# Attention key-pass on the tensor engine: mask addition in 64-row halves, with the row-max score jobs interleaved into each half step

A Trainium2 kernel in raw Bass, reviewed for correctness before it was run.

## The reference

~~~python
import numpy as np
import jax
import jax.numpy as jnp
def _softmax(x, axis=-1):
    return jax.nn.softmax(x, axis=axis)
def _gelu(x):
    return jax.nn.gelu(x, approximate=True)
def _silu(x):
    return jax.nn.silu(x)
def _sigmoid(x):
    return jax.nn.sigmoid(x)
def _layernorm(x, axis=-1, eps=1e-05):
    m = jnp.mean(x, axis=axis, keepdims=True)
    v = jnp.var(x, axis=axis, keepdims=True)
    return (x - m) / jnp.sqrt(v + eps)
def _scatter_add(tgt, idx, src, axis=0):
    return tgt.at[idx].add(src)
def _segment_sum(src, seg, n):
    return jax.ops.segment_sum(src, seg, n)
kernel_name = 'mk_adj_seq_d2_adj_r2_86c053'
def setup_inputs(seed: int=0):
    np.random.seed(seed)
    _w = jnp.asarray
    def _rec_inputs():
        import jax
        import jax.numpy as jnp
        _gk = jax.random.key(seed)
        x = -0.000929 + 1 * jax.random.normal(jax.random.fold_in(_gk, 1), (4096, 128), jnp.float32)
        _w = (1.0 + jnp.arange(4096, dtype=jnp.float32)) ** (-0.5)
        _w = _w / _w.mean()
        _pij = jnp.clip(0.00390625 * _w[:, None] * _w[None, :], 0.0, 1.0)
        _a = jax.random.uniform(jax.random.fold_in(_gk, 2), (4096, 4096)) < _pij
        _a = jnp.logical_or(_a, jnp.eye(4096, dtype=bool))
        adj = _a.astype(jnp.int32)
        return (x, adj)
    x, adj = _rec_inputs()
    def _L0_gnn_setup():
        import jax, jax.numpy as jnp
        import numpy as np
        DIM = 128
        HEADS = 8
        DIM_FF = 512
        N = 2048
        HEAD_DIM = DIM // HEADS
        SCALE = HEAD_DIM ** (-0.5)
        def layer_norm(x, gamma, beta, eps=1e-05):
            mu = jnp.mean(x, axis=-1, keepdims=True)
            var = jnp.var(x, axis=-1, keepdims=True)
            return (x - mu) * jax.lax.rsqrt(var + eps) * gamma + beta
        key = jax.random.key(seed)
        ks = jax.random.split(key, 8)
        x = jax.random.normal(ks[0], (N, DIM), dtype=jnp.float32)
        adj = jax.random.randint(ks[1], (N, N), 0, 2, dtype=jnp.int32)
        adj = adj.at[jnp.arange(N), jnp.arange(N)].set(1)
        s = 1.0 / np.sqrt(DIM)
        w_qkv = jax.random.normal(ks[2], (DIM, 3 * DIM), dtype=jnp.float32) * s
        w_proj = jax.random.normal(ks[3], (DIM, DIM), dtype=jnp.float32) * s
        b_proj = jnp.zeros((DIM,), jnp.float32)
        w1 = jax.random.normal(ks[4], (DIM, DIM_FF), dtype=jnp.float32) * s
        b1 = jnp.zeros((DIM_FF,), jnp.float32)
        w2 = jax.random.normal(ks[5], (DIM_FF, DIM), dtype=jnp.float32) / np.sqrt(DIM_FF)
        b2 = jnp.zeros((DIM,), jnp.float32)
        g1 = jnp.ones((DIM,), jnp.float32)
        be1 = jnp.zeros((DIM,), jnp.float32)
        g2 = jnp.ones((DIM,), jnp.float32)
        be2 = jnp.zeros((DIM,), jnp.float32)
        return {'x': x, 'adj': adj, 'w_qkv': w_qkv, 'w_proj': w_proj, 'b_proj': b_proj, 'w1': w1, 'b1': b1, 'w2': w2, 'b2': b2, 'g1': g1, 'be1': be1, 'g2': g2, 'be2': be2}
    _L0_gnn_all = _L0_gnn_setup()
    _L0_gnn_in = {k: v for k, v in _L0_gnn_all.items() if k in ('w_qkv', 'w_proj', 'b_proj', 'w1', 'b1', 'w2', 'b2', 'g1', 'be1', 'g2', 'be2')}
    del _L0_gnn_all
    def _L1_gnn_setup():
        import jax, jax.numpy as jnp
        import numpy as np
        DIM = 128
        HEADS = 8
        DIM_FF = 512
        N = 2048
        HEAD_DIM = DIM // HEADS
        SCALE = HEAD_DIM ** (-0.5)
        def layer_norm(x, gamma, beta, eps=1e-05):
            mu = jnp.mean(x, axis=-1, keepdims=True)
            var = jnp.var(x, axis=-1, keepdims=True)
            return (x - mu) * jax.lax.rsqrt(var + eps) * gamma + beta
        key = jax.random.key(seed)
        ks = jax.random.split(key, 8)
        x = jax.random.normal(ks[0], (N, DIM), dtype=jnp.float32)
        adj = jax.random.randint(ks[1], (N, N), 0, 2, dtype=jnp.int32)
        adj = adj.at[jnp.arange(N), jnp.arange(N)].set(1)
        s = 1.0 / np.sqrt(DIM)
        w_qkv = jax.random.normal(ks[2], (DIM, 3 * DIM), dtype=jnp.float32) * s
        w_proj = jax.random.normal(ks[3], (DIM, DIM), dtype=jnp.float32) * s
        b_proj = jnp.zeros((DIM,), jnp.float32)
        w1 = jax.random.normal(ks[4], (DIM, DIM_FF), dtype=jnp.float32) * s
        b1 = jnp.zeros((DIM_FF,), jnp.float32)
        w2 = jax.random.normal(ks[5], (DIM_FF, DIM), dtype=jnp.float32) / np.sqrt(DIM_FF)
        b2 = jnp.zeros((DIM,), jnp.float32)
        g1 = jnp.ones((DIM,), jnp.float32)
        be1 = jnp.zeros((DIM,), jnp.float32)
        g2 = jnp.ones((DIM,), jnp.float32)
        be2 = jnp.zeros((DIM,), jnp.float32)
        return {'x': x, 'adj': adj, 'w_qkv': w_qkv, 'w_proj': w_proj, 'b_proj': b_proj, 'w1': w1, 'b1': b1, 'w2': w2, 'b2': b2, 'g1': g1, 'be1': be1, 'g2': g2, 'be2': be2}
    _L1_gnn_all = _L1_gnn_setup()
    _L1_gnn_in = {k: v for k, v in _L1_gnn_all.items() if k in ('w_qkv', 'w_proj', 'b_proj', 'w1', 'b1', 'w2', 'b2', 'g1', 'be1', 'g2', 'be2')}
    del _L1_gnn_all
    return {'x': x, 'adj': adj, 'L0_gnn_w_qkv': _L0_gnn_in['w_qkv'], 'L0_gnn_w_proj': _L0_gnn_in['w_proj'], 'L0_gnn_b_proj': _L0_gnn_in['b_proj'], 'L0_gnn_w1': _L0_gnn_in['w1'], 'L0_gnn_b1': _L0_gnn_in['b1'], 'L0_gnn_w2': _L0_gnn_in['w2'], 'L0_gnn_b2': _L0_gnn_in['b2'], 'L0_gnn_g1': _L0_gnn_in['g1'], 'L0_gnn_be1': _L0_gnn_in['be1'], 'L0_gnn_g2': _L0_gnn_in['g2'], 'L0_gnn_be2': _L0_gnn_in['be2'], 'L1_gnn_w_qkv': _L1_gnn_in['w_qkv'], 'L1_gnn_w_proj': _L1_gnn_in['w_proj'], 'L1_gnn_b_proj': _L1_gnn_in['b_proj'], 'L1_gnn_w1': _L1_gnn_in['w1'], 'L1_gnn_b1': _L1_gnn_in['b1'], 'L1_gnn_w2': _L1_gnn_in['w2'], 'L1_gnn_b2': _L1_gnn_in['b2'], 'L1_gnn_g1': _L1_gnn_in['g1'], 'L1_gnn_be1': _L1_gnn_in['be1'], 'L1_gnn_g2': _L1_gnn_in['g2'], 'L1_gnn_be2': _L1_gnn_in['be2']}
def reference(x, adj, L0_gnn_w_qkv, L0_gnn_w_proj, L0_gnn_b_proj, L0_gnn_w1, L0_gnn_b1, L0_gnn_w2, L0_gnn_b2, L0_gnn_g1, L0_gnn_be1, L0_gnn_g2, L0_gnn_be2, L1_gnn_w_qkv, L1_gnn_w_proj, L1_gnn_b_proj, L1_gnn_w1, L1_gnn_b1, L1_gnn_w2, L1_gnn_b2, L1_gnn_g1, L1_gnn_be1, L1_gnn_g2, L1_gnn_be2):
    import jax
    import jax.numpy as jnp
    def _L0_gnn_ref(x, adj, w_qkv, w_proj, b_proj, w1, b1, w2, b2, g1, be1, g2, be2):
        import jax, jax.numpy as jnp
        import numpy as np
        DIM = 128
        HEADS = 8
        DIM_FF = 512
        N = 2048
        HEAD_DIM = DIM // HEADS
        SCALE = HEAD_DIM ** (-0.5)
        def layer_norm(x, gamma, beta, eps=1e-05):
            mu = jnp.mean(x, axis=-1, keepdims=True)
            var = jnp.var(x, axis=-1, keepdims=True)
            return (x - mu) * jax.lax.rsqrt(var + eps) * gamma + beta
        n = x.shape[0]
        qkv = layer_norm(x, g1, be1) @ w_qkv
        qkv = qkv.reshape(n, 3, HEADS, HEAD_DIM)
        q, k, v = (qkv[:, 0], qkv[:, 1], qkv[:, 2])
        scores = jnp.einsum('nhd,mhd->hnm', q, k) * SCALE
        mask = (adj != 0)[None, :, :]
        scores = jnp.where(mask, scores, -jnp.inf)
        attn = jax.nn.softmax(scores, axis=-1)
        out = jnp.einsum('hnm,mhd->nhd', attn, v).reshape(n, DIM)
        x = x + out @ w_proj + b_proj
        h2 = layer_norm(x, g2, be2)
        ff = jax.nn.gelu(h2 @ w1 + b1) @ w2 + b2
        return x + ff
    def _L1_gnn_ref(x, adj, w_qkv, w_proj, b_proj, w1, b1, w2, b2, g1, be1, g2, be2):
        import jax, jax.numpy as jnp
        import numpy as np
        DIM = 128
        HEADS = 8
        DIM_FF = 512
        N = 2048
        HEAD_DIM = DIM // HEADS
        SCALE = HEAD_DIM ** (-0.5)
        def layer_norm(x, gamma, beta, eps=1e-05):
            mu = jnp.mean(x, axis=-1, keepdims=True)
            var = jnp.var(x, axis=-1, keepdims=True)
            return (x - mu) * jax.lax.rsqrt(var + eps) * gamma + beta
        n = x.shape[0]
        qkv = layer_norm(x, g1, be1) @ w_qkv
        qkv = qkv.reshape(n, 3, HEADS, HEAD_DIM)
        q, k, v = (qkv[:, 0], qkv[:, 1], qkv[:, 2])
        scores = jnp.einsum('nhd,mhd->hnm', q, k) * SCALE
        mask = (adj != 0)[None, :, :]
        scores = jnp.where(mask, scores, -jnp.inf)
        attn = jax.nn.softmax(scores, axis=-1)
        out = jnp.einsum('hnm,mhd->nhd', attn, v).reshape(n, DIM)
        x = x + out @ w_proj + b_proj
        h2 = layer_norm(x, g2, be2)
        ff = jax.nn.gelu(h2 @ w1 + b1) @ w2 + b2
        return x + ff
    x = _L0_gnn_ref(x, adj, L0_gnn_w_qkv, L0_gnn_w_proj, L0_gnn_b_proj, L0_gnn_w1, L0_gnn_b1, L0_gnn_w2, L0_gnn_b2, L0_gnn_g1, L0_gnn_be1, L0_gnn_g2, L0_gnn_be2)
    x = _L1_gnn_ref(x, adj, L1_gnn_w_qkv, L1_gnn_w_proj, L1_gnn_b_proj, L1_gnn_w1, L1_gnn_b1, L1_gnn_w2, L1_gnn_b2, L1_gnn_g1, L1_gnn_be1, L1_gnn_g2, L1_gnn_be2)
    return x
_drawn_inputs = setup_inputs
def setup_inputs(seed=0):
    import zlib
    import numpy as np
    out = dict(_drawn_inputs(seed))
    spreads = {'L0_gnn_b_proj': (0.0, 0.1),
     'L0_gnn_b1': (0.0, 0.1),
     'L0_gnn_b2': (0.0, 0.1),
     'L0_gnn_g1': (1.0, 0.2),
     'L0_gnn_be1': (0.0, 0.1),
     'L0_gnn_g2': (1.0, 0.2),
     'L0_gnn_be2': (0.0, 0.1),
     'L1_gnn_b_proj': (0.0, 0.1),
     'L1_gnn_b1': (0.0, 0.1),
     'L1_gnn_b2': (0.0, 0.1),
     'L1_gnn_g1': (1.0, 0.2),
     'L1_gnn_be1': (0.0, 0.1),
     'L1_gnn_g2': (1.0, 0.2),
     'L1_gnn_be2': (0.0, 0.1)}
    factors = {}
    for name, (base, spread) in spreads.items():
        noise = np.random.default_rng([zlib.crc32(name.encode()), seed]).standard_normal(out[name].shape)
        drawn = base * np.exp(spread * noise) if base else spread * noise
        out[name] = jnp.asarray(drawn.astype(out[name].dtype))
    for name, factor in factors.items():
        out[name] = (out[name] * factor).astype(out[name].dtype)
    return out
~~~

## The kernel before

This version passed the check below.

~~~python
from contextlib import ExitStack
import concourse.bass as bass
from concourse import mybir
ALU = mybir.AluOpType
ACT = mybir.ActivationFunctionType
AXIS = mybir.AxisListType
F32 = mybir.dt.float32
F32R = mybir.dt.float32r
BF16 = mybir.dt.bfloat16
I32 = mybir.dt.int32
U32 = mybir.dt.uint32
P = 128
N = 4096
HEADS, HD = 8, 16
PAIRS = HEADS // 2
FF = 512
LAYERS = 2
EPS = 1e-5
SCALE = HD ** -0.5
MASKED = -(2.0 ** 100)
LOWEST = -3e38
TILE = 512
NB = N // TILE
NS = TILE // P
MT = N // P
CHUNK = 1024
NC = N // CHUNK
KROWS = 3 * HD
BROWS = KROWS + 2
VW = HD + 1
A_BANKS = 3
P_SLOTS = 3
Q_SLOTS = 3
T_SLOTS = 4
LEAD = 16
JOBS, JOB_AT = [], {}
for _nb in range(NB):
    for _u in range(NS * 8 * HEADS):
        if _nb > 0 and _u == 4:
            for _p in range(PAIRS):
                JOB_AT["turn", _nb - 1, _p] = len(JOBS)
                JOBS.append(("turn", _nb - 1, _p, 0, 0))
        _q, _mb, _h = _u // (8 * HEADS), _u // HEADS % 8, _u % HEADS
        JOB_AT["score", _nb, _q, _mb, _h] = len(JOBS)
        JOBS.append(("score", _nb, _q, _mb, _h))
for _p in range(PAIRS):
    JOB_AT["turn", NB - 1, _p] = len(JOBS)
    JOBS.append(("turn", NB - 1, _p, 0, 0))
NJ = len(JOBS)
FIRST_JOBS = NS * 8 * HEADS + PAIRS + LEAD
STEPS = NB * 2 * MT
def jobs_before(t):
    nb, r = t // (2 * MT), t % (2 * MT)
    return min(FIRST_JOBS + nb * (NS * 8 * HEADS + PAIRS) + 4 * r + min(r, PAIRS), NJ)
def step_of_job(j):
    return (j - FIRST_JOBS) * 2 * MT / (NS * 8 * HEADS + PAIRS)
def chunk_jobs(nb, q, c):
    return JOB_AT["score", nb, q, 2 * c, 0], JOB_AT["score", nb, q, 2 * c + 1, HEADS - 1]
C_QK, C_V, C_PROJ, C_W1, C_W2 = 0, 1024, 1152, 1280, 1792
C_BP, C_B2, C_G1, C_BE1, C_G2, C_BE2, C_B1 = 2304, 2432, 2560, 2561, 2562, 2563, 2564
WCOLS = 2568
S_Q, S_K, S_ONES = 0, 1, 2
def gnn_kernel(nc, x, adj, adj_t, weights, signs, ident, ident_f, out):
    ctx = ExitStack()
    with ctx:
        def sb(name, shape, dt):
            return ctx.enter_context(nc.sbuf_tensor(name, shape, dt))
        def sem(name):
            return ctx.enter_context(nc.semaphore(name))
        q_dram = nc.dram_tensor("q_dram", (NB, P, PAIRS, TILE), F32, kind="Internal").ap()
        o_dram = nc.dram_tensor("attn_dram", (NB, P, 2, TILE), F32, kind="Internal").ap()
        idb = sb("idb", [P, P], BF16)
        idf = sb("idf", [P, P], F32)
        sgn = sb("sgn", [P, 4], F32)
        minus_half = sb("minus_half", [P, NS], F32)
        wts = sb("wts", [P, WCOLS], F32)
        k_t = sb("k_t", [P, PAIRS, N], F32R)
        q_t = sb("q_t", [P, Q_SLOTS, PAIRS, TILE], F32R)
        v_sb = sb("v_sb", [P, MT, HEADS * VW + 16], F32)
        adj_in = sb("adj_in", [P, 2, CHUNK], I32)
        adjt_in = sb("adjt_in", [P, T_SLOTS, TILE], I32)
        mask_n = sb("mask_n", [P, 2, CHUNK], BF16)
        spill = sb("spill", [P, A_BANKS, TILE], BF16)
        pmax = sb("pmax", [P, 2, NS * HEADS, 8], F32)
        neg = sb("neg", [P, NS * HEADS], F32)
        neg_hi = sb("neg_hi", [P, NS * HEADS], F32)
        stage = sb("stage", [P, NS * PAIRS, P], F32)
        o_sb = sb("o_sb", [P, 2, TILE], F32)
        arena = sb("arena", [P, P_SLOTS * 4 * TILE + MT * TILE // 2], F32)
        p_buf = arena[:, 0:P_SLOTS * 4 * TILE].rearrange("p (s j c) -> p s j c", s=P_SLOTS, j=4)
        mask_t = arena[:, P_SLOTS * 4 * TILE:].bitcast(BF16).rearrange("p (s c) -> p s c", s=MT)
        at = [0]
        def carve(cols):
            a = arena[:, at[0]:at[0] + cols]
            at[0] += cols
            return a
        xt = carve(2 * NS * P).rearrange("p (s t c) -> p s t c", s=2, t=NS)
        xn = carve(2 * NS * P).rearrange("p (s t c) -> p s t c", s=2, t=NS)
        xn_t = carve(2 * TILE).rearrange("p (s c) -> p s c", s=2)
        stats = carve(NS * 6).rearrange("p (t c) -> p t c", t=NS)
        mv = carve(2 * NS * 2).rearrange("p (s t c) -> p s t c", s=2, t=NS)
        ve = carve(NS)
        rstd = carve(2 * NS).rearrange("p (s t) -> p s t", s=2)
        shared = at[0]
        t1 = carve(4 * TILE).rearrange("p (s c) -> p s c", s=4)
        q_out = carve(2 * PAIRS * TILE).rearrange("p (s i c) -> p s i c", s=2, i=PAIRS)
        at[0] = shared
        o_in = carve(2 * TILE).rearrange("p (a c) -> p a c", a=2)
        rsum = carve(NS * HEADS)
        attn = carve(NS * P)
        attn_t = carve(TILE)
        x2 = carve(NS * P)
        x2_b = carve(NS * P)
        x3 = carve(NS * P)
        g_t = carve(4 * TILE).rearrange("p (f c) -> p f c", f=4)
        PS = ctx.enter_context(nc.psum_tensor("PS", [P, 8, TILE], F32))
        ps_b, ps_o, ps_a = PS[:, 0:4, :], PS[:, 4, :], PS[:, 5:8, :]
        loaded, w_here, x_copied, set_up, phase_end = (
            sem("loaded"), sem("w_here"), sem("x_copied"), sem("set_up"), sem("phase_end"))
        x_loaded = [sem("x_loaded_0"), sem("x_loaded_1")]
        var_ready, rstd_ready = sem("var_ready"), sem("rstd_ready")
        xn_ready, xn_turned, xn_kept = sem("xn_ready"), sem("xn_turned"), sem("xn_kept")
        qk_ready, t1_ready, qk_kept, v_ready, v_kept = (
            sem("qk_ready"), sem("t1_ready"), sem("qk_kept"), sem("v_ready"), sem("v_kept"))
        q_stored = [sem("q_stored_0"), sem("q_stored_1")]
        q_loaded = [sem(f"q_loaded_{i}") for i in range(Q_SLOTS)]
        adj_loaded, adjt_loaded = [sem("adj_loaded_0"), sem("adj_loaded_1")], [
            sem(f"adjt_loaded_{i}") for i in range(T_SLOTS)]
        n_clamped, n_made, t_clamped, t_made = sem("n_clamped"), sem("n_made"), sem("t_clamped"), sem("t_made")
        a_scored, a_done, neg_ready = sem("a_scored"), sem("a_done"), sem("neg_ready")
        b_scored, b_exped, pv_done, o_kept = sem("b_scored"), sem("b_exped"), sem("pv_done"), sem("o_kept")
        o_stored = [sem("o_stored_0"), sem("o_stored_1")]
        o_loaded, o_turned, attn_ready = sem("o_loaded"), sem("o_turned"), sem("attn_ready")
        attn_turned, attn_kept, proj_ready = sem("attn_turned"), sem("attn_kept"), sem("proj_ready")
        hid_ready, gelu_done, ff_ready, x3_ready, out_stored = (
            sem("hid_ready"), sem("gelu_done"), sem("ff_ready"), sem("x3_ready"), sem("out_stored"))
        def phase_barrier(eng, n):
            eng.drain().then_inc(phase_end, 1)
            eng.wait_ge(phase_end, 5 * n)
        def mask_order(ahead_n, ahead_t):
            order = []
            for nb in range(NB):
                for q in range(NS):
                    for c in range(NC):
                        order.append((step_of_job(chunk_jobs(nb, q, c)[0]) - ahead_n, "n", (nb * NS + q) * NC + c))
                for s in range(MT):
                    order.append((nb * 2 * MT + s - ahead_t, "t", nb * MT + s))
            return sorted(order)
        NCH, NTT = NB * NS * NC, NB * MT
        block = ctx.enter_context(nc.Block())
        @block.sync
        def _(sp):
            sp.dma_start(out.rearrange("(a b) c -> a (b c)", a=P), x.rearrange("(a b) c -> a (b c)", a=P)).then_inc(x_copied, 16)
            def x_rows(g):
                return out[g * TILE:(g + 1) * TILE, :].rearrange("(t p) c -> p t c", p=P)
            def load_n(L, i):
                sub, c = i // NC, i % NC
                gi = L * NCH + i
                if gi >= 2:
                    sp.wait_ge(n_made, gi - 1)
                sp.dma_start(adj_in[:, gi % 2, :], adj[sub * P:(sub + 1) * P, c * CHUNK:(c + 1) * CHUNK]).then_inc(adj_loaded[gi % 2], 16)
            def load_t(L, i):
                nb, s = i // MT, i % MT
                gi = L * NTT + i
                if gi >= T_SLOTS:
                    sp.wait_ge(t_made, gi - T_SLOTS + 1)
                sp.dma_start(adjt_in[:, gi % T_SLOTS, :],
                             adj_t[s * P:(s + 1) * P, nb * TILE:(nb + 1) * TILE]).then_inc(adjt_loaded[gi % T_SLOTS], 16)
            def load_q(L, nb):
                if nb >= Q_SLOTS:
                    sp.wait_ge(b_scored, L * 2 * STEPS + (nb - Q_SLOTS + 1) * 4 * MT)
                slot = (L * NB + nb) % Q_SLOTS
                sp.dma_start(q_t[:, slot].rearrange("p i c -> p (i c)").bitcast(F32),
                             q_dram[nb].rearrange("p i c -> p (i c)")).then_inc(q_loaded[slot], 16)
            def store_o(L, i):
                gi = L * 2 * NB + i
                sp.wait_ge(o_kept, gi + 1)
                sp.dma_start(o_dram[i // 2, :, i % 2, :], o_sb[:, gi % 2, :]).then_inc(o_stored[gi % 2], 16)
            for L in range(LAYERS):
                if L > 0:
                    sp.wait_ge(ff_ready, L * NB)
                sp.dma_start(wts[:], weights[L]).then_inc(w_here, 16)
                if L == 0:
                    sp.wait_ge(x_copied, 16)
                for g in range(NB + 2):
                    gi, gx = L * NB + g, 2 * L * NB + g
                    if g < NB:
                        if gx >= 2:
                            sp.wait_ge(xn_ready, gx - 1)
                        sp.dma_start(xt[:, gx % 2], x_rows(g)).then_inc(x_loaded[gx % 2], 16)
                    if g >= 2:
                        sp.wait_ge(qk_kept, (gi - 2) * 2 * PAIRS + PAIRS)
                        sp.dma_start(q_dram[g - 2].rearrange("p i c -> p (i c)"),
                                     q_out[:, g % 2].rearrange("p i c -> p (i c)")).then_inc(q_stored[g % 2], 16)
                sp.wait_ge(q_stored[0], (L + 1) * NB // 2 * 16)
                sp.wait_ge(q_stored[1], (L + 1) * NB // 2 * 16)
                phase_barrier(sp, 3 * L + 1)
                order = [(step - 4, kind, i) for step, kind, i in mask_order(5, 6)]
                for nb in range(NB):
                    order.append((step_of_job(JOB_AT["score", nb, 0, 0, 0]) - 12, "q", nb))
                for i in range(2 * NB):
                    order.append(((i + 1) * MT + 3, "o", i))
                for _, kind, i in sorted(order):
                    if kind == "n":
                        load_n(L, i)
                    if kind == "t":
                        load_t(L, i)
                    if kind == "q":
                        load_q(L, i)
                    if kind == "o":
                        store_o(L, i)
                sp.wait_ge(o_stored[0], (L + 1) * NB * 16)
                sp.wait_ge(o_stored[1], (L + 1) * NB * 16)
                phase_barrier(sp, 3 * L + 2)
                for g in range(NB + 1):
                    gi, gx = L * NB + g, (2 * L + 1) * NB + g
                    if g < NB:
                        if gi >= 1:
                            sp.wait_ge(o_turned, gi)
                        sp.dma_start(o_in, o_dram[g]).then_inc(o_loaded, 16)
                        sp.wait_ge(xn_ready, gx - 1)
                        if g >= 1:
                            sp.wait_ge(x3_ready, gi - 1)
                        sp.dma_start(xt[:, gx % 2], x_rows(g)).then_inc(x_loaded[gx % 2], 16)
                    if g >= 1:
                        sp.wait_ge(x3_ready, gi)
                        sp.dma_start(x_rows(g - 1), x3.rearrange("p (t c) -> p t c", t=NS)).then_inc(out_stored, 16)
                sp.wait_ge(out_stored, (L + 1) * NB * 16)
                phase_barrier(sp, 3 * L + 3)
        @block.tensor
        def _(pe):
            pe.wait_ge(set_up, 2)
            def turn_normed(gx):
                pe.wait_ge(xn_ready, gx + 1)
                if gx >= 2:
                    pe.wait_ge(xn_kept, gx - 1)
                for t in range(NS):
                    mm = pe.transpose(PS[:, gx % 2, t * P:(t + 1) * P], xn[:, gx % 2, t, :], idf[:])
                mm.then_inc(xn_turned, 1)
            def project_group(gi, gx):
                pe.wait_ge(xn_kept, gx + 1)
                for i in range(2 * PAIRS):
                    k = gi * 2 * PAIRS + i
                    if k >= 4:
                        pe.wait_ge(qk_kept, k - 3)
                    pe.matmul(PS[:, 2 + i % 4, :], wts[:, C_QK + i * P:C_QK + (i + 1) * P], xn_t[:, gx % 2, :],
                              start=True, stop=True).then_inc(qk_ready, 1)
                if gi >= 2:
                    pe.wait_ge(v_kept, gi - 1)
                for t in range(NS):
                    mm = pe.matmul(PS[:, 6 + gi % 2, t * P:(t + 1) * P], xn_t[:, gx % 2, t * P:(t + 1) * P],
                                   wts[:, C_V:C_PROJ], start=True, stop=True)
                mm.then_inc(v_ready, 1)
            def project(L):
                turn_normed(2 * L * NB)
                for g in range(NB):
                    gi, gx = L * NB + g, 2 * L * NB + g
                    if g + 1 < NB:
                        turn_normed(gx + 1)
                    project_group(gi, gx)
            def a_job(L, j):
                kind, nb, q, mb, h = JOBS[j]
                base = L * NJ
                bank = ps_a[:, j % A_BANKS, :]
                if j >= A_BANKS:
                    pe.wait_ge(a_done, base + j - A_BANKS + 1)
                if kind == "score":
                    if q == 0 and mb == 0 and h == 0:
                        pe.wait_ge(q_loaded[(L * NB + nb) % Q_SLOTS], ((L * NB + nb) // Q_SLOTS + 1) * 16)
                    pair, r0 = h // 2, 64 * (h % 2)
                    pe.matmul(bank, q_t[r0:r0 + KROWS, (L * NB + nb) % Q_SLOTS, pair, q * P:(q + 1) * P],
                              k_t[r0:r0 + KROWS, pair, mb * TILE:(mb + 1) * TILE], start=True, stop=True).then_inc(a_scored, 1)
                else:
                    pair = q
                    if pair == 0:
                        pe.wait_ge(neg_ready, L * NB + nb + 1)
                    for t in range(NS):
                        mm = pe.transpose(bank[:, t * P:(t + 1) * P], stage[:, t * PAIRS + pair, :], idf[:])
                    mm.then_inc(a_scored, 1)
            def gather_v(L, t):
                quad, s = t // MT % 2, t % MT
                pe.wait_ge(b_exped, L * 2 * STEPS + 2 * t + 2)
                if s == 0:
                    done = L * 2 * NB + t // MT
                    if done > 0:
                        pe.wait_ge(o_kept, done)
                for j in range(4):
                    h = 4 * quad + j
                    mm = pe.matmul(ps_o[32 * j:32 * j + 32, :], v_sb[:, s, h * VW:h * VW + 32],
                                   p_buf[:, t % P_SLOTS, j, :], start=s == 0, stop=s == MT - 1, skip_group_check=True)
                mm.then_inc(pv_done, 1)
            def b_step(L, t):
                nb, quad, s = t // (2 * MT), t // MT % 2, t % MT
                jobs = range(jobs_before(t), jobs_before(t + 1))
                for half in range(2):
                    pair = 2 * quad + half
                    k = 2 * t + half
                    if k >= 2:
                        pe.wait_ge(b_exped, L * 2 * STEPS + k - 1)
                    if s == 0:
                        pe.wait_ge(a_done, L * NJ + JOB_AT["turn", nb, pair] + 1)
                    for hh in range(2):
                        r0 = 64 * hh
                        pe.matmul(ps_b[:, 2 * half + hh, :], k_t[r0:r0 + BROWS, pair, s * P:(s + 1) * P],
                                  q_t[r0:r0 + BROWS, (L * NB + nb) % Q_SLOTS, pair, :], start=True, stop=False)
                pe.wait_ge(t_made, L * NTT + nb * MT + s + 1)
                for half in range(2):
                    for hh in range(2):
                        mm = pe.matmul(ps_b[:, 2 * half + hh, :], idb[:], mask_t[:, s, :], start=False, stop=True)
                    mm.then_inc(b_scored, 1)
                if t > 0:
                    gather_v(L, t - 1)
                for j in jobs:
                    a_job(L, j)
            def attend(L):
                for j in range(FIRST_JOBS):
                    a_job(L, j)
                for t in range(STEPS):
                    b_step(L, t)
                gather_v(L, STEPS - 1)
            def turn_o(gi):
                pe.wait_ge(o_loaded, (gi + 1) * 16)
                if gi > 0:
                    pe.wait_ge(attn_kept, gi)
                    pe.wait_ge(x3_ready, gi - 1 if gi > 1 else 0)
                for t in range(NS):
                    for half in range(2):
                        i = 2 * t + half
                        mm = pe.transpose(PS[:, 1 + i // 4, (i % 4) * P:(i % 4 + 1) * P],
                                          o_in[:, half, t * P:(t + 1) * P], idf[:])
                mm.then_inc(o_turned, 1)
            def turn_attn(gi):
                pe.wait_ge(attn_ready, gi + 1)
                for t in range(NS):
                    mm = pe.transpose(PS[:, 1, t * P:(t + 1) * P], attn[:, t * P:(t + 1) * P], idf[:])
                mm.then_inc(attn_turned, 1)
            def project_attn(gi):
                pe.wait_ge(attn_kept, gi + 1)
                for t in range(NS):
                    mm = pe.matmul(PS[:, 2, t * P:(t + 1) * P], attn_t[:, t * P:(t + 1) * P],
                                   wts[:, C_PROJ:C_W1], start=True, stop=True)
                mm.then_inc(proj_ready, 1)
            def turn_normed_2(gx):
                pe.wait_ge(xn_ready, gx + 1)
                pe.wait_ge(xn_kept, gx)
                for t in range(NS):
                    mm = pe.transpose(PS[:, 0, t * P:(t + 1) * P], xn[:, gx % 2, t, :], idf[:])
                mm.then_inc(xn_turned, 1)
            def hidden(gi, gx, f):
                if f == 0:
                    pe.wait_ge(xn_kept, gx + 1)
                if gi > 0:
                    pe.wait_ge(gelu_done, gi * 4 - 3 + f)
                pe.matmul(PS[:, 4 + f, :], wts[:, C_W1 + f * P:C_W1 + (f + 1) * P], xn_t[:, gx % 2, :],
                          start=True, stop=True).then_inc(hid_ready, 1)
            def second_layer(gi):
                pe.wait_ge(gelu_done, gi * 4 + 4)
                if gi > 0:
                    pe.wait_ge(x3_ready, gi)
                for t in range(NS):
                    for f in range(4):
                        mm = pe.matmul(PS[:, 3, t * P:(t + 1) * P], g_t[:, f, t * P:(t + 1) * P],
                                       wts[:, C_W2 + f * P:C_W2 + (f + 1) * P], start=f == 0, stop=f == 3)
                mm.then_inc(ff_ready, 1)
            def feed_forward(L):
                turn_o(L * NB)
                turn_attn(L * NB)
                project_attn(L * NB)
                for g in range(NB):
                    gi, gx = L * NB + g, (2 * L + 1) * NB + g
                    turn_normed_2(gx)
                    if g + 1 < NB:
                        turn_o(gi + 1)
                    for f in range(3):
                        hidden(gi, gx, f)
                    if g + 1 < NB:
                        turn_attn(gi + 1)
                    hidden(gi, gx, 3)
                    if g + 1 < NB:
                        project_attn(gi + 1)
                    second_layer(gi)
            for L in range(LAYERS):
                pe.wait_ge(w_here, 16 * (L + 1))
                project(L)
                phase_barrier(pe, 3 * L + 1)
                attend(L)
                phase_barrier(pe, 3 * L + 2)
                feed_forward(L)
                phase_barrier(pe, 3 * L + 3)
        @block.scalar
        def _(act):
            act.dma_start(idb[:], ident).then_inc(loaded, 16)
            act.dma_start(idf[:], ident_f).then_inc(loaded, 16)
            act.dma_start(sgn[:], signs).then_inc(loaded, 16)
            act.wait_ge(loaded, 48)
            act.drain().then_inc(set_up, 1)
            def keep_normed(gx, bank, scale_col, bias_col):
                act.wait_ge(xn_turned, gx + 1)
                nc.scalar.activation(xn_t[:, gx % 2, :], PS[:, bank, :], ACT.Identity, bias=wts[:, bias_col:bias_col + 1],
                                     scale=wts[:, scale_col:scale_col + 1]).then_inc(xn_kept, 1)
            def round_qk(gi):
                for i in range(2 * PAIRS):
                    k = gi * 2 * PAIRS + i
                    act.wait_ge(qk_ready, k + 1)
                    if k >= 4:
                        act.wait_ge(qk_kept, k - 3)
                    dst = t1[:, i % 4, :].bitcast(F32R)
                    if i < PAIRS:
                        nc.scalar.activation(dst, PS[:, 2 + i % 4, :], ACT.Copy).then_inc(t1_ready, 1)
                    else:
                        nc.scalar.activation(dst, PS[:, 2 + i % 4, :], ACT.Identity, bias=sgn[:, S_ONES:S_ONES + 1],
                                             scale=1.0).then_inc(t1_ready, 1)
            def keep_v(gi, g):
                act.wait_ge(v_ready, gi + 1)
                nc.scalar.activation(
                    v_sb[:, g * NS:(g + 1) * NS, 0:HEADS * VW].rearrange("p t (h d) -> p t h d", d=VW)[:, :, :, 0:HD],
                    PS[:, 6 + gi % 2, :].rearrange("p (t h d) -> p t h d", t=NS, d=HD), ACT.Copy).then_inc(v_kept, 1)
            def project(L):
                keep_normed(2 * L * NB, 0, C_G1, C_BE1)
                for g in range(NB):
                    gi, gx = L * NB + g, 2 * L * NB + g
                    if g + 1 < NB:
                        if g >= 1:
                            act.wait_ge(v_ready, gi)
                        keep_normed(gx + 1, (gx + 1) % 2, C_G1, C_BE1)
                    round_qk(gi)
                    keep_v(gi, g)
            def exp_pair(L, t, half):
                k = L * 2 * STEPS + 2 * t + half
                act.wait_ge(b_scored, k + 1)
                if half == 0 and t >= P_SLOTS:
                    act.wait_ge(pv_done, L * STEPS + t - P_SLOTS + 1)
                nc.scalar.activation(p_buf[:, t % P_SLOTS, 2 * half:2 * half + 2, :], ps_b[:, 2 * half:2 * half + 2, :],
                                     ACT.Exp, scale=SCALE).then_inc(b_exped, 1)
            def keep_o(L, i):
                gi = L * 2 * NB + i
                act.wait_ge(pv_done, L * STEPS + (i + 1) * MT)
                if gi >= 2:
                    act.wait_ge(o_stored[gi % 2], gi // 2 * 16)
                nc.scalar.copy(o_sb[:, gi % 2, :], ps_o[:, :]).then_inc(o_kept, 1)
            def attend(L):
                for t in range(STEPS):
                    exp_pair(L, t, 0)
                    if t > 1 and t % MT == 1:
                        keep_o(L, t // MT - 1)
                    exp_pair(L, t, 1)
                keep_o(L, 2 * NB - 1)
            def keep_attn(gi):
                act.wait_ge(attn_turned, gi + 1)
                if gi > 0:
                    act.wait_ge(proj_ready, gi)
                nc.scalar.copy(attn_t, PS[:, 1, :]).then_inc(attn_kept, 1)
            def gelu(gi, f):
                if f == 0 and gi > 0:
                    act.wait_ge(ff_ready, gi)
                act.wait_ge(hid_ready, gi * 4 + f + 1)
                nc.scalar.activation(g_t[:, f, :], PS[:, 4 + f, :], ACT.Gelu_apprx_tanh,
                                     bias=wts[:, C_B1 + f:C_B1 + f + 1]).then_inc(gelu_done, 1)
            def feed_forward(L):
                keep_attn(L * NB)
                for g in range(NB):
                    gi, gx = L * NB + g, (2 * L + 1) * NB + g
                    keep_normed(gx, 0, C_G2, C_BE2)
                    for f in range(3):
                        gelu(gi, f)
                    if g + 1 < NB:
                        keep_attn(gi + 1)
                    gelu(gi, 3)
            for L in range(LAYERS):
                act.wait_ge(w_here, 16 * (L + 1))
                project(L)
                phase_barrier(act, 3 * L + 1)
                attend(L)
                phase_barrier(act, 3 * L + 2)
                feed_forward(L)
                phase_barrier(act, 3 * L + 3)
        @block.vector
        def _(dve):
            dve.memset(minus_half[:], -0.5)
            dve.memset(stage[:], 0.0)
            dve.memset(v_sb[:], 0.0)
            dve.drain()
            dve.memset(v_sb[:, :, 0:HEADS * VW].rearrange("p t (h d) -> p t h d", d=VW)[:, :, :, HD:VW], 1.0)
            dve.drain().then_inc(set_up, 1)
            def norm_stats(src, gx):
                for t in range(NS):
                    dve.bn_stats(stats[:, t, :], src[:, t, :])
                dve.drain()
                for t in range(NS):
                    last = dve.bn_aggr(mv[:, gx % 2, t, :], stats[:, t, :])
                last.then_inc(var_ready, 1)
                dve.drain()
            def norm_rows(src, gx):
                dve.wait_ge(rstd_ready, gx + 1)
                if gx >= 2:
                    dve.wait_ge(xn_turned, gx - 1)
                for t in range(NS):
                    last = dve.tensor_scalar(xn[:, gx % 2, t, :], src[:, t, :], mv[:, gx % 2, t, 0:1],
                                             rstd[:, gx % 2, t:t + 1], ALU.subtract, ALU.mult)
                last.then_inc(xn_ready, 1)
            def split_qk(gi, g):
                for i in range(2 * PAIRS):
                    k = gi * 2 * PAIRS + i
                    dve.wait_ge(t1_ready, k + 1)
                    if i < PAIRS:
                        if i == 0 and gi >= 2:
                            dve.wait_ge(q_stored[g % 2], gi // 2 * 16)
                        dst, col = q_out[:, g % 2, i, :].bitcast(F32R), S_Q
                    else:
                        dst, col = k_t[:, i - PAIRS, g * TILE:(g + 1) * TILE], S_K
                    dve.scalar_tensor_tensor(dst, t1[:, i % 4, :], sgn[:, col:col + 1], PS[:, 2 + i % 4, :],
                                             ALU.mult, ALU.add).then_inc(qk_kept, 1)
            def project(L):
                gx0 = 2 * L * NB
                dve.wait_ge(x_loaded[gx0 % 2], (gx0 // 2 + 1) * 16)
                norm_stats(xt[:, gx0 % 2], gx0)
                for g in range(NB):
                    gi, gx = L * NB + g, gx0 + g
                    norm_rows(xt[:, gx % 2], gx)
                    if g + 1 < NB:
                        dve.wait_ge(x_loaded[(gx + 1) % 2], ((gx + 1) // 2 + 1) * 16)
                        norm_stats(xt[:, (gx + 1) % 2], gx + 1)
                    if g >= 1:
                        split_qk(gi - 1, g - 1)
                split_qk(L * NB + NB - 1, NB - 1)
            def take_max(L, j):
                kind, nb, q, mb, h = JOBS[j]
                if h == 0 and mb % 2 == 0:
                    dve.wait_ge(n_made, L * NCH + (nb * NS + q) * NC + mb // 2 + 1)
                ca = L * NCH + (nb * NS + q) * NC + mb // 2
                dve.wait_ge(a_scored, L * NJ + j + 1)
                dve.tensor_tensor_reduce(spill[:, j % A_BANKS, :], ps_a[:, j % A_BANKS, :],
                                         mask_n[:, ca % 2, (mb % 2) * TILE:(mb % 2 + 1) * TILE],
                                         1.0, LOWEST, ALU.add, ALU.max,
                                         pmax[:, nb % 2, q * HEADS + h, mb:mb + 1]).then_inc(a_done, 1)
            def split_neg(L, nb):
                dve.drain()
                dve.tensor_reduce(neg[:], pmax[:, nb % 2], AXIS.X, ALU.max, negate=True)
                dve.drain()
                dve.tensor_copy(neg_hi[:].bitcast(F32R), neg[:])
                dve.drain()
                rows = stage[:].rearrange("p g (a c) -> p g a c", a=2)
                hi, lo = rows[:, :, :, KROWS:KROWS + 1], rows[:, :, :, KROWS + 1:KROWS + 2]
                dve.tensor_copy(hi, neg_hi[:].rearrange("p (g a c) -> p g a c", a=2, c=1))
                dve.tensor_tensor(lo, neg[:].rearrange("p (g a c) -> p g a c", a=2, c=1),
                                  neg_hi[:].rearrange("p (g a c) -> p g a c", a=2, c=1), ALU.subtract)
                dve.drain().then_inc(neg_ready, 1)
            def add_neg(L, j):
                _, nb, pair, _, _ = JOBS[j]
                dve.wait_ge(a_scored, L * NJ + j + 1)
                rows = q_t[:, (L * NB + nb) % Q_SLOTS, pair, :]
                dve.tensor_tensor(rows, ps_a[:, j % A_BANKS, :], rows.bitcast(F32), ALU.add).then_inc(a_done, 1)
            def attend(L):
                for j in range(NJ):
                    if JOBS[j][0] == "score":
                        take_max(L, j)
                        if JOBS[j][2:] == (NS - 1, 7, HEADS - 1):
                            split_neg(L, JOBS[j][1])
                    else:
                        add_neg(L, j)
            x2v = x2.rearrange("p (t c) -> p t c", t=NS)
            def row_bias(col):
                return wts[:, col:col + P].rearrange("p (a c) -> p a c", a=1).broadcast_to([P, NS, P])
            def normalise(gi):
                dve.wait_ge(o_turned, gi + 1)
                rows = PS[:, 1:3, :].rearrange("p b (g d) -> p (b g) d", d=32)
                sums = rsum.rearrange("p (g d) -> p g d", d=1)
                dve.reciprocal(sums, rows[:, :, HD:HD + 1])
                dve.drain()
                if gi > 0:
                    dve.wait_ge(attn_turned, gi)
                dve.tensor_tensor(attn.rearrange("p (g d) -> p g d", d=HD), rows[:, :, 0:HD],
                                  sums.broadcast_to([P, NS * HEADS, HD]), ALU.mult).then_inc(attn_ready, 1)
            def first_half(gi, gx):
                normalise(gi)
                dve.wait_ge(x_loaded[gx % 2], (gx // 2 + 1) * 16)
                dve.tensor_tensor(x2v, xt[:, gx % 2], row_bias(C_BP), ALU.add)
                dve.drain()
                dve.wait_ge(proj_ready, gi + 1)
                dve.tensor_tensor(x2, PS[:, 2, :], x2, ALU.add)
                dve.drain()
                norm_stats(x2v, gx)
                norm_rows(x2v, gx)
            def add_output_bias():
                dve.tensor_tensor(x2_b.rearrange("p (t c) -> p t c", t=NS), x2v, row_bias(C_B2), ALU.add)
                dve.drain()
            def second_half(gi):
                dve.wait_ge(ff_ready, gi + 1)
                if gi > 0:
                    dve.wait_ge(out_stored, gi * 16)
                dve.tensor_tensor(x3, PS[:, 3, :], x2_b, ALU.add).then_inc(x3_ready, 1)
                dve.drain()
            def feed_forward(L):
                first_half(L * NB, (2 * L + 1) * NB)
                add_output_bias()
                for g in range(NB - 1):
                    first_half(L * NB + g + 1, (2 * L + 1) * NB + g + 1)
                    second_half(L * NB + g)
                    add_output_bias()
                second_half(L * NB + NB - 1)
            for L in range(LAYERS):
                dve.wait_ge(w_here, 16 * (L + 1))
                project(L)
                phase_barrier(dve, 3 * L + 1)
                attend(L)
                phase_barrier(dve, 3 * L + 2)
                feed_forward(L)
                phase_barrier(dve, 3 * L + 3)
        @block.gpsimd
        def _(pool):
            pool.wait_ge(set_up, 2)
            def rstds(gx0):
                for g in range(NB):
                    gx = gx0 + g
                    pool.wait_ge(var_ready, gx + 1)
                    pool.tensor_scalar(ve, mv[:, gx % 2, :, 1], EPS, None, ALU.add)
                    pool.drain()
                    if gx >= 2:
                        pool.wait_ge(xn_ready, gx - 1)
                    pool.tensor_tensor(rstd[:, gx % 2, :], ve, minus_half[:], ALU.pow).then_inc(rstd_ready, 1)
                    pool.drain()
            def mask_rows(L, i):
                gi = L * NCH + i
                pool.wait_ge(adj_loaded[gi % 2], (gi // 2 + 1) * 16)
                pool.tensor_scalar(adj_in[:, gi % 2, :], adj_in[:, gi % 2, :].bitcast(U32), 1.0, 0.0,
                                   ALU.min, ALU.max).then_inc(n_clamped, 1)
                if i >= 2:
                    j = i - 2
                    pool.wait_ge(a_done, L * NJ + chunk_jobs(j // NC // NS, j // NC % NS, j % NC)[1] + 1)
                pool.wait_ge(n_clamped, gi + 1)
                pool.tensor_scalar(mask_n[:, gi % 2, :], adj_in[:, gi % 2, :], -MASKED, MASKED,
                                   ALU.mult, ALU.add).then_inc(n_made, 1)
            def mask_keys(L, i):
                gi = L * NTT + i
                nb, s = i // MT, i % MT
                slot = gi % T_SLOTS
                pool.wait_ge(adjt_loaded[slot], (gi // T_SLOTS + 1) * 16)
                pool.tensor_scalar(adjt_in[:, slot, :], adjt_in[:, slot, :].bitcast(U32), 1.0, 0.0,
                                   ALU.min, ALU.max).then_inc(t_clamped, 1)
                if nb > 0:
                    pool.wait_ge(b_scored, L * 2 * STEPS + 2 * ((nb - 1) * 2 * MT + MT + s) + 2)
                pool.wait_ge(t_clamped, gi + 1)
                pool.tensor_scalar(mask_t[:, s, :], adjt_in[:, slot, :], -MASKED, MASKED,
                                   ALU.mult, ALU.add).then_inc(t_made, 1)
            def masks(L):
                for _, kind, i in mask_order(5, 6):
                    if kind == "n":
                        mask_rows(L, i)
                    else:
                        mask_keys(L, i)
            for L in range(LAYERS):
                rstds(2 * L * NB)
                phase_barrier(pool, 3 * L + 1)
                masks(L)
                phase_barrier(pool, 3 * L + 2)
                rstds((2 * L + 1) * NB)
                phase_barrier(pool, 3 * L + 3)
def kernel(**inputs):
    import numpy as np
    import ml_dtypes
    import concourse.bacc as bacc
    from concourse.bass_utils import run_bass_kernel_spmd
    nc = bacc.Bacc("TRN2", target_bir_lowering=False, num_devices=1, dynamic_dma_scratch_size=1024)
    arrays, aps = {}, {}
    def give(name, a):
        a = np.ascontiguousarray(a)
        arrays[f"in_{name}"] = a
        aps[name] = nc.dram_tensor(f"in_{name}", a.shape, mybir.dt.from_np(a.dtype), kind="ExternalInput").ap()
        return aps[name]
    give("x", inputs["x"])
    give("adj", inputs["adj"])
    give("adj_t", np.asarray(inputs["adj"]).T)
    def packed(l):
        w = {n: np.asarray(inputs[f"L{l}_gnn_{n}"]) for n in (
            "w_qkv", "w_proj", "b_proj", "w1", "b1", "w2", "b2", "g1", "be1", "g2", "be2")}
        a = np.zeros((P, WCOLS), np.float32)
        for i in range(2 * PAIRS):
            for hh in range(2):
                first = i // PAIRS * P + (2 * (i % PAIRS) + hh) * HD
                for part in range(3):
                    at = C_QK + i * P + hh * 64 + part * HD
                    a[:, at:at + HD] = w["w_qkv"][:, first:first + HD]
        a[:, C_V:C_PROJ] = w["w_qkv"][:, 2 * P:3 * P]
        a[:, C_PROJ:C_W1] = w["w_proj"]
        a[:, C_W1:C_W2] = w["w1"]
        a[:, C_W2:C_BP] = w["w2"].reshape(4, P, P).transpose(1, 0, 2).reshape(P, FF)
        a[:, C_BP:C_B2] = w["b_proj"][None, :]
        a[:, C_B2:C_G1] = w["b2"][None, :]
        for col, n in ((C_G1, "g1"), (C_BE1, "be1"), (C_G2, "g2"), (C_BE2, "be2")):
            a[:, col] = w[n]
        a[:, C_B1:C_B1 + 4] = w["b1"].reshape(4, P).T
        return a
    weights = [give(f"weights_{l}", packed(l)) for l in range(LAYERS)]
    signs = np.zeros((2, 64, 4), np.float32)
    signs[:, 2 * HD:3 * HD, S_Q] = -1.0
    signs[:, HD:2 * HD, S_K] = -1.0
    signs[:, KROWS:BROWS, S_K] = 1.0
    signs[:, KROWS:BROWS, S_ONES] = 1.0
    sgn = give("signs", signs.reshape(P, 4))
    ident = give("ident", np.eye(P, dtype=ml_dtypes.bfloat16))
    ident_f = give("ident_f", np.eye(P, dtype=np.float32))
    out = nc.dram_tensor("out_dram", (N, P), F32, kind="ExternalOutput").ap()
    gnn_kernel(nc, aps["x"], aps["adj"], aps["adj_t"], weights, sgn, ident, ident_f, out)
    r = run_bass_kernel_spmd(nc, [arrays], core_ids=[0])
    return r.results[0]["out_dram"]
~~~

## The change

The second attention pass adds the adjacency mask to the scores through an identity matmul that fills the whole 128-row array. The change cuts each mask addition into two 64-row products, so that row tiles 0 and 64 can work side by side on different PSUM banks. The row-max and transpose jobs that used to run at the end of a step are now placed inside each half, where they keep apart the two mask halves that go to one bank. When no suitable job is available, the half step falls back to the full-height mask matmul.

~~~diff
--- before.py
+++ after.py
@@ -288,31 +288,48 @@
                     h = 4 * quad + j
                     mm = pe.matmul(ps_o[32 * j:32 * j + 32, :], v_sb[:, s, h * VW:h * VW + 32],
                                    p_buf[:, t % P_SLOTS, j, :], start=s == 0, stop=s == MT - 1, skip_group_check=True)
                 mm.then_inc(pv_done, 1)
+            def score_b(L, t, j):
+                nb, quad, s = t // (2 * MT), t // MT % 2, t % MT
+                r0, pair = 64 * (j % 2), 2 * quad + j // 2
+                return pe.matmul(ps_b[:, j, :], k_t[r0:r0 + BROWS, pair, s * P:(s + 1) * P],
+                                 q_t[r0:r0 + BROWS, (L * NB + nb) % Q_SLOTS, pair, :], start=True, stop=False)
+            def add_mask(s, j, part):
+                r0 = 64 * part
+                return pe.matmul(ps_b[:, j, :], idb[r0:r0 + 64, :], mask_t[r0:r0 + 64, s, :],
+                                 start=False, stop=part != j % 2)
+            def apart(mine):
+                return any(JOBS[j][0] == "turn" or JOBS[j][4] % 2 for j in mine)
             def b_step(L, t):
                 nb, quad, s = t // (2 * MT), t // MT % 2, t % MT
                 jobs = range(jobs_before(t), jobs_before(t + 1))
+                pe.wait_ge(t_made, L * NTT + nb * MT + s + 1)
                 for half in range(2):
                     pair = 2 * quad + half
                     k = 2 * t + half
+                    mine = jobs[2 * half:2 * half + 2 + half]
                     if k >= 2:
                         pe.wait_ge(b_exped, L * 2 * STEPS + k - 1)
                     if s == 0:
                         pe.wait_ge(a_done, L * NJ + JOB_AT["turn", nb, pair] + 1)
                     for hh in range(2):
-                        r0 = 64 * hh
-                        pe.matmul(ps_b[:, 2 * half + hh, :], k_t[r0:r0 + BROWS, pair, s * P:(s + 1) * P],
-                                  q_t[r0:r0 + BROWS, (L * NB + nb) % Q_SLOTS, pair, :], start=True, stop=False)
-                pe.wait_ge(t_made, L * NTT + nb * MT + s + 1)
-                for half in range(2):
-                    for hh in range(2):
-                        mm = pe.matmul(ps_b[:, 2 * half + hh, :], idb[:], mask_t[:, s, :], start=False, stop=True)
-                    mm.then_inc(b_scored, 1)
+                        score_b(L, t, 2 * half + hh)
+                    if apart(mine):
+                        add_mask(s, 2 * half, 0)
+                        add_mask(s, 2 * half + 1, 1)
+                        for j in mine:
+                            a_job(L, j)
+                        add_mask(s, 2 * half + 1, 0)
+                        add_mask(s, 2 * half, 1).then_inc(b_scored, 1)
+                    else:
+                        for j in mine:
+                            a_job(L, j)
+                        for hh in range(2):
+                            mm = pe.matmul(ps_b[:, 2 * half + hh, :], idb[:], mask_t[:, s, :], start=False, stop=True)
+                        mm.then_inc(b_scored, 1)
                 if t > 0:
                     gather_v(L, t - 1)
-                for j in jobs:
-                    a_job(L, j)
             def attend(L):
                 for j in range(FIRST_JOBS):
                     a_job(L, j)
                 for t in range(STEPS):
~~~

## The check

The check is the build for the chip, then a run in the instruction-level simulator with its race detector on. The run must end, and the outputs must be finite and agree with the reference within bounds. The ways it can end:

A. it passes
B. a data race: two accesses to the same memory (SBUF, PSUM or DRAM) that nothing orders, a PSUM bank conflict among them
C. a semaphore race: a wait that different increments can meet, or an increment or clear that is not ordered with a wait and can change what the wait sees
D. deadlock or hang: instructions wait on each other for ever, whether the build finds the cycle, the simulator stops, or the run times out
E. NaN or inf turns up in an output or on the way
F. wrong values: finite, but they differ from the reference by more than the check allows
G. a read of memory that was never written or still holds another tile's data, or an access out of bounds
H. the build refuses the kernel: no space, an operand or instruction that the hardware rules do not allow, or a check of the builder such as low-precision accumulation
I. the chip stops the program with an error

## The review, before the run

**Row tiles on one PSUM bank (least trusted).** The Trainium skill's PSUM page says TensorE writes from different row tiles to one bank at the same time collide, and that software must prevent it.

Call the tiles T0 and T64. One half with jobs [even, odd] issues:
1. score T0 → bank b
2. score T64 → b+1
3. mask T0 → b
4. mask T64 → b+1
5. even job, T0 → banks 5–7
6. odd job, T64 → banks 5–7
7. mask T0 → b+1
8. mask T64 → b

- Write 7 could meet write 4. Job 6 sits on T64 after 4, and 7 cannot start before 6, because the skill's TensorE page has matmuls starting and ending in program order.
- Write 8 could meet write 3, but 7 already follows 3 on T0.
- So only an odd-head or full-height job is needed, which is what `JOBS[j][0] == "turn" or JOBS[j][4] % 2` tests.
- Order [odd, even] works the same way.
- Job index and head have equal parity, because all block offsets are multiples of 4. Any two consecutive score jobs therefore include an odd head.
- Where `mine` is empty (all of nb=7 and the end of nb=6), the full-height mask runs.

A detector that demands a full-array matmul or a semaphore between the two tiles would still object.

**Accumulation flags.** `stop=part != j % 2` gives False then True for even j (parts 0, 1) and for odd j (parts 1, 0). Each bank has one start and one stop. Transposes and scores between them go to banks 5–7, so no open group's bits are cleared.

**Mask value.** `idb[r0:r0+64, :]` against `mask_t[r0:r0+64, s, :]` gives the mask on 64 output rows and zero on the rest. The two parts sum to the full mask. K=64 at partitions 0 and 64 is legal.

**Job coverage.** A step has 4 jobs, or 5 for r<4. `jobs[0:2]` and `jobs[2:5]` cover all of them once, in order. The turns for nb+1 fall at r=60 (jobs 520–523 for nb=0); the last ones, 2076–2079, fall at r=59 of nb=6. All are issued before step (nb+1)·64 waits for them.

**b_scored.** There is still one increment per half, on the last matmul of that half, so in-order completion covers write 7 too. The Exp wait `k + 1`, the mask reuse wait and the q slot wait `(nb - Q_SLOTS + 1) * 4 * MT` keep their meaning.

**Deadlock.**
- `t_made` is now awaited before the scores. Pool makes that mask at order key t−6. Its reuse wait needs step t−32, and the row masks ahead of it need jobs from several steps earlier.
- Jobs now precede b_scored. Job j needs `a_done` for j−3, hence DVE and `n_made`. Mask keys ahead of that chunk need b_scored from about 31 steps back.
- `neg_ready` needs only scores already issued.
- `gather_v(t-1)` now follows the jobs. At t=33 it needs `o_kept`. ACT reaches keep_o after Exp(33,0), and keep_o needs the gather issued in step 32. No cycle.
- Exp of step t needs the gather of t−3, issued in step t−2.
- SP's attention-output store at key (i+1)·32+3 trails keep_o at (i+1)·32+1, so it does not block the loads.

**Bank reuse.** `b_exped >= k-1` still precedes both scores of a half, so Exp has left those banks. Banks 5–7 keep their `a_done` wait. ps_o keeps its `o_kept` wait.

**SBUF reuse.** mask_t is rewritten only after both halves of the quad-1 step. q_t slots and stage are untouched by the change.

**Uninitialised reads and numerics.** No new buffer appears. The extra additions are zeros.

Chances: A 77, B 11, C 1, D 4, E 1, F 2, G 1, H 2, I 1.
Forecast: A.

## The result

The version failed with a data race.

~~~text
PsumBankConflict: PSUM bank conflict (core 0): PE WRITE(PS) and the earlier PE WRITE(PS) both use PSUM bank 1, partitions 0-31, and nothing orders them: the earlier instruction is PE instruction #420 and engine PE is only synchronized with PE instructions through #415. PSUM collision: two Tensor Engine matmuls from different row tiles (stationary operands at SBUF partitions 64 and 0, tiling mode 64x128) write the same PSUM bank quadrant (partitions 0-127 and 0-127) without ordering. The PE array runs different row tiles of one tiling mode concurrently; on trn2 this is NRT error 1004 (PSUM_COLLISION) at 4 or more fp32 columns per matmul and silently wrong sums at 1-2 columns. Order the two with a semaphore wait, or put them on different banks. (neuron-cc's scheduler fences such pairs, in a pass concourse does not run; Tile serializes the accesses to each PSUM bank.)
Prior Instruction I-2661 :  PE Matmult out=[dt.float32@PS_set+512:[[4096, 128], [1, 512]]] in=[dt.bfloat16@arena_set+1847296:[[28672, 64], [1, 512]], dt.bfloat16@idb_set+8192:[[128, 64], [1, 128]]] start_tensor_calc=False stop_tensor_calc=False tile_size=(64, 128) tile_position=(64, 0) 
Current Instruction I-2666 :  PE Matmult out=[dt.float32@PS_set+512:[[4096, 128], [1, 512]]] in=[dt.bfloat16@arena_set+12288:[[28672, 64], [1, 512]], dt.bfloat16@idb_set:[[128, 64], [1, 128]]] start_tensor_calc=False stop_tensor_calc=True tile_size=(64, 128) tile_position=(0, 0) 
~~~

## The repair

A later version passed the same check. Against the failing version:

~~~diff
--- before.py
+++ after.py
@@ -128,6 +128,7 @@
             sem(f"adjt_loaded_{i}") for i in range(T_SLOTS)]
         n_clamped, n_made, t_clamped, t_made = sem("n_clamped"), sem("n_made"), sem("t_clamped"), sem("t_made")
         a_scored, a_done, neg_ready = sem("a_scored"), sem("a_done"), sem("neg_ready")
+        half_added = sem("half_added")
         b_scored, b_exped, pv_done, o_kept = sem("b_scored"), sem("b_exped"), sem("pv_done"), sem("o_kept")
         o_stored = [sem("o_stored_0"), sem("o_stored_1")]
         o_loaded, o_turned, attn_ready = sem("o_loaded"), sem("o_turned"), sem("attn_ready")
@@ -230,6 +231,7 @@
         @block.tensor
         def _(pe):
             pe.wait_ge(set_up, 2)
+            added = [0]
             def turn_normed(gx):
                 pe.wait_ge(xn_ready, gx + 1)
                 if gx >= 2:
@@ -298,8 +300,6 @@
                 r0 = 64 * part
                 return pe.matmul(ps_b[:, j, :], idb[r0:r0 + 64, :], mask_t[r0:r0 + 64, s, :],
                                  start=False, stop=part != j % 2)
-            def apart(mine):
-                return any(JOBS[j][0] == "turn" or JOBS[j][4] % 2 for j in mine)
             def b_step(L, t):
                 nb, quad, s = t // (2 * MT), t // MT % 2, t % MT
                 jobs = range(jobs_before(t), jobs_before(t + 1))
@@ -314,11 +314,13 @@
                         pe.wait_ge(a_done, L * NJ + JOB_AT["turn", nb, pair] + 1)
                     for hh in range(2):
                         score_b(L, t, 2 * half + hh)
-                    if apart(mine):
+                    if len(mine) >= 2:
                         add_mask(s, 2 * half, 0)
-                        add_mask(s, 2 * half + 1, 1)
+                        add_mask(s, 2 * half + 1, 1).then_inc(half_added, 1)
+                        added[0] += 1
                         for j in mine:
                             a_job(L, j)
+                        pe.wait_ge(half_added, added[0])
                         add_mask(s, 2 * half + 1, 0)
                         add_mask(s, 2 * half, 1).then_inc(b_scored, 1)
                     else:
~~~

## Which parts matter

Each of these was run through the same check:

- only the part of the repair at lines 131 to 131 (from `b_scored, b_exped, pv_done, o_kept = sem("b_scored"), sem("b_exped"), `) of the failing version: failed with a data race, as before
- only the part of the repair at lines 233 to 233 (from `def turn_normed(gx):`) of the failing version: failed with a data race, as before
- the repair without its part at lines 301 to 302 (from `def apart(mine):`) of the failing version: passed the check

## Why

**The two writes.** Both instructions in the message write `PS_set+512`, which is bank 1, that is `ps_b[:, 1, :]`.
- The earlier one reads `arena_set+1847296` = 12288 + 64·28672. That is `mask_t` slot s=0 from partition 64: `add_mask(s, 2 * half + 1, 1)` with half=0, in row tile 64.
- The later one reads `arena_set+12288`, the same slot from partition 0: `add_mask(s, 2 * half + 1, 0)`, in row tile 0.

**Which trip.** Matmuls and transposes issued before step t=0 of layer 0:
- Projection: 8·4 + 8·12 = 128.
- The first 276 jobs: 272 scores plus 4 turns of 4 transposes = 288.
- Total: 416.

The step then issues two scores and two mask halves, #417 to #420. Counting from one without the phase drain, or from zero with it, gives the same numbers. So #420 is the row-tile-64 mask half in the first half of t=0.

I-2661 and I-2666 also have room for exactly two jobs of one wait and one matmul each.

**Why nothing orders them.** Between the two writes PE only runs `for j in mine:` with `a_job(L, j)`. `jobs_before(0)` is 276, so `mine` is jobs 276 and 277 (heads 0 and 1). Job 277 waits `a_done` >= 275, which proves that job 274 is done. Job 274 is matmul #415, and the message says "only synchronized with PE instructions through #415".

The odd-head job on tile 64 does not count as an order. No wait helps in any half either. A half has at most three jobs, and each waits for the job three places earlier, so no `a_done` wait reaches a mask matmul of its own half. The `q_loaded` and `neg_ready` waits that a few jobs add concern still earlier work.

`apart` therefore tests for the wrong thing. It asks for an odd-head job (row tile 64) or a full-height transpose in between, where the checker asks for a semaphore wait between the two row tiles, or different banks. The fallback with the full-height mask has a different tiling mode. The earlier version used only that form, with no wait on the PE writes, and passed.

**The repair.** Three pieces work together:
- the semaphore `half_added`;
- the counter `added = [0]`;
- in `b_step`, `.then_inc(half_added, 1)` on the row-tile-64 mask half and `pe.wait_ge(half_added, added[0])` after the jobs.

The wait puts completion of write #420 before the second pair of mask halves. The row-tile-0 mask half on bank 0 (#419) has no increment of its own. It is covered because matmuls complete in program order and the checker counts "through" an instruction number.

The counter lives outside the layer loop and rises once per emitted increment, so each wait asks for an exact cumulative value. This is a real ordering and not a silenced check.

**What the runs of parts show.**
- The semaphore declaration alone and the counter alone each failed as before, because neither orders anything.
- Removing `apart` is clean-up: the repair that keeps the function passed.
- The `b_step` hunk alone was not run. It names a semaphore and a counter that the other two parts create.
- Replacing `apart(mine)` by `len(mine) >= 2` was not run separately. By count the two agree: every half has zero, two or three jobs, and two consecutive score jobs include an odd head.

The interleaving, the early `t_made` wait, the split flags and the late `gather_v` stand unchanged in the version that passed.

**Not settled.** The run stopped at the first conflict. Whether halves whose jobs include full-height turns would also have been reported is not shown.

## On a chip

The Trainium skill's PSUM page measures this class on trn2: two TensorE writes from different row tiles of one tiling mode into one bank and quadrant give error 1004 at four or more fp32 columns, and these matmuls have 512. Whether this exact spacing, with a tile-64 job and an `a_done` wait in between, would really overlap on a chip is not shown, so harm is possible but not proven.

## The review in hindsight

The review found the right pair and called it the least trusted place, then closed it with this step: "Job 6 sits on T64 after 4, and 7 cannot start before 6, because the skill's TensorE page has matmuls starting and ending in program order." In-order starts and ends do not separate two writes. Write 7 may start once job 6 has started, and nothing there says that write 4 has finished draining into PSUM. That a matmul on the same row tile starts only after its predecessor's writes have landed was assumed, not read anywhere.

The PSUM rule that it summed up as "software must prevent it" asks for synchronisation, so the test to apply was which wait covers write 4. The code answers that: in the reported half the only waits in between are `pe.wait_ge(a_done, base + j - A_BANKS + 1)`, three jobs back, and no half has more than three jobs. No such wait can reach that half's masks.

The review even wrote that a detector demanding "a full-array matmul or a semaphore between the two tiles would still object". The check includes a race detector, yet B got only 11.

Its other findings on flags, job coverage, deadlock and reuse fit the repaired version, which passed with those lines unchanged.

## What to carry to other kernels

When a change splits a matmul into row tiles, list every pair of writes from different row tiles of one tiling mode to one PSUM bank and quadrant, and name the wait or explicit drain that covers the earlier one. An intervening matmul, even on the same row tile, was not accepted as an order by the race detector. Count how far back each existing wait reaches: here the wait for a ring of three banks proves completion only through the job three places earlier.
